# Building the edge-weight half of the one-hot value operand on ScalarE instead of VectorE for the later groups of the edge sort

A Trainium2 kernel in raw Bass, reviewed for correctness before it was run.

## The reference

~~~python
import numpy as np
import jax
import jax.numpy as jnp
def _softmax(x, axis=-1):
    return jax.nn.softmax(x, axis=axis)
def _gelu(x):
    return jax.nn.gelu(x, approximate=True)
def _silu(x):
    return jax.nn.silu(x)
def _sigmoid(x):
    return jax.nn.sigmoid(x)
def _layernorm(x, axis=-1, eps=1e-05):
    m = jnp.mean(x, axis=axis, keepdims=True)
    v = jnp.var(x, axis=axis, keepdims=True)
    return (x - m) / jnp.sqrt(v + eps)
def _scatter_add(tgt, idx, src, axis=0):
    return tgt.at[idx].add(src)
def _segment_sum(src, seg, n):
    return jax.ops.segment_sum(src, seg, n)
kernel_name = 'mk_gnn_ffn_d1_gnn_r8_68f33d'
def setup_inputs(seed: int=0):
    np.random.seed(seed)
    _w = jnp.asarray
    def _rec_inputs():
        import jax
        import jax.numpy as jnp
        _gk = jax.random.key(seed)
        x = -0.0003713 + 1 * jax.random.normal(jax.random.fold_in(_gk, 1), (6250, 256), jnp.float32)
        _s = jax.random.randint(jax.random.fold_in(_gk, 2), (50000,), 0, 6250, jnp.int32)
        _d = jax.random.randint(jax.random.fold_in(_gk, 3), (50000,), 0, 6250, jnp.int32)
        _loop = jnp.arange(6250, dtype=jnp.int32)
        src = jnp.concatenate([_s, _d, _loop])
        dst = jnp.concatenate([_d, _s, _loop])
        _o = jnp.argsort(dst, stable=True)
        src = src[_o]
        dst = dst[_o]
        edge_weight = jax.random.uniform(jax.random.fold_in(_gk, 12), (106250,), jnp.float32, 0.0, 0.999998)
        return (x, src, dst, edge_weight)
    x, src, dst, edge_weight = _rec_inputs()
    def _L0_gnn_setup():
        import jax, jax.numpy as jnp
        import numpy as np
        N = 6250
        E = 100000
        F_IN = 256
        F_OUT = 256
        key = jax.random.key(seed)
        k1, k2, k3, k4, k5, k6 = jax.random.split(key, 6)
        x = jax.random.normal(k1, (N, F_IN), dtype=jnp.float32)
        edge_index = jax.random.randint(k2, (2, E), 0, N, dtype=jnp.int64)
        edge_values = jax.random.uniform(k3, (E,), dtype=jnp.float32)
        s_w = float(np.sqrt(6.0 / (F_IN + F_OUT)))
        s_a = float(np.sqrt(6.0 / (F_OUT + 1)))
        W = jax.random.uniform(k4, (F_IN, F_OUT), dtype=jnp.float32, minval=-s_w, maxval=s_w)
        a1 = jax.random.uniform(k5, (F_OUT, 1), dtype=jnp.float32, minval=-s_a, maxval=s_a)
        a2 = jax.random.uniform(k6, (F_OUT, 1), dtype=jnp.float32, minval=-s_a, maxval=s_a)
        return {'x': x, 'edge_index': edge_index, 'edge_values': edge_values, 'W': W, 'a1': a1, 'a2': a2}
    _L0_gnn_all = _L0_gnn_setup()
    _L0_gnn_in = {k: v for k, v in _L0_gnn_all.items() if k in ('W', 'a1', 'a2')}
    del _L0_gnn_all
    def _L0_ffn_setup():
        import jax, jax.numpy as jnp
        import numpy as np
        DIM = 256
        H = 8
        D = 64
        G = 64
        INNER = H * D
        SCALE = D ** (-0.5)
        key = jax.random.key(seed)
        ks = jax.random.split(key, 12)
        B, N = (4, 2048)
        x = jax.random.normal(ks[0], (B, N, DIM), dtype=jnp.float32)
        s = lambda fan_in: 1.0 / np.sqrt(fan_in)
        W_fx = jax.random.normal(ks[1], (DIM, INNER), dtype=jnp.float32) * s(DIM)
        b_fx = jnp.zeros((INNER,), dtype=jnp.float32)
        W_x = jax.random.normal(ks[2], (DIM, INNER), dtype=jnp.float32) * s(DIM)
        b_x = jnp.zeros((INNER,), dtype=jnp.float32)
        A = jax.random.normal(ks[3], (G, D), dtype=jnp.float32)
        Q, _ = jnp.linalg.qr(A.T)
        W_slice = Q[:, :G].astype(jnp.float32)
        b_slice = jnp.zeros((G,), dtype=jnp.float32)
        W_q = jax.random.normal(ks[4], (D, D), dtype=jnp.float32) * s(D)
        W_k = jax.random.normal(ks[5], (D, D), dtype=jnp.float32) * s(D)
        W_v = jax.random.normal(ks[6], (D, D), dtype=jnp.float32) * s(D)
        W_out = jax.random.normal(ks[7], (INNER, DIM), dtype=jnp.float32) * s(INNER)
        b_out = jnp.zeros((DIM,), dtype=jnp.float32)
        temperature = jnp.ones((1, H, 1, 1), dtype=jnp.float32) * 0.5
        return {'x': x, 'W_fx': W_fx, 'b_fx': b_fx, 'W_x': W_x, 'b_x': b_x, 'W_slice': W_slice, 'b_slice': b_slice, 'W_q': W_q, 'W_k': W_k, 'W_v': W_v, 'W_out': W_out, 'b_out': b_out, 'temperature': temperature}
    _L0_ffn_all = _L0_ffn_setup()
    _L0_ffn_in = {k: v for k, v in _L0_ffn_all.items() if k in ('W_fx', 'b_fx', 'W_x', 'b_x', 'W_slice', 'b_slice', 'W_q', 'W_k', 'W_v', 'W_out', 'b_out', 'temperature')}
    del _L0_ffn_all
    return {'x': x, 'src': src, 'dst': dst, 'edge_weight': edge_weight, 'L0_gnn_W': _L0_gnn_in['W'], 'L0_gnn_a1': _L0_gnn_in['a1'], 'L0_gnn_a2': _L0_gnn_in['a2'], 'L0_ffn_W_fx': _L0_ffn_in['W_fx'], 'L0_ffn_b_fx': _L0_ffn_in['b_fx'], 'L0_ffn_W_x': _L0_ffn_in['W_x'], 'L0_ffn_b_x': _L0_ffn_in['b_x'], 'L0_ffn_W_slice': _L0_ffn_in['W_slice'], 'L0_ffn_b_slice': _L0_ffn_in['b_slice'], 'L0_ffn_W_q': _L0_ffn_in['W_q'], 'L0_ffn_W_k': _L0_ffn_in['W_k'], 'L0_ffn_W_v': _L0_ffn_in['W_v'], 'L0_ffn_W_out': _L0_ffn_in['W_out'], 'L0_ffn_b_out': _L0_ffn_in['b_out'], 'L0_ffn_temperature': _L0_ffn_in['temperature']}
def reference(x, src, dst, edge_weight, L0_gnn_W, L0_gnn_a1, L0_gnn_a2, L0_ffn_W_fx, L0_ffn_b_fx, L0_ffn_W_x, L0_ffn_b_x, L0_ffn_W_slice, L0_ffn_b_slice, L0_ffn_W_q, L0_ffn_W_k, L0_ffn_W_v, L0_ffn_W_out, L0_ffn_b_out, L0_ffn_temperature):
    import jax
    import jax.numpy as jnp
    def _L0_gnn_ref(x, edge_index, edge_values, W, a1, a2):
        import jax, jax.numpy as jnp
        import numpy as np
        N = 6250
        E = 100000
        F_IN = 256
        F_OUT = 256
        n = x.shape[0]
        row, col = (edge_index[0], edge_index[1])
        support = x @ W
        r_D = jax.nn.sigmoid(support @ a2)
        gated = r_D * support
        msg = gated[col] * edge_values[:, None]
        out = jax.ops.segment_sum(msg, row, num_segments=n)
        sumnorm = jax.ops.segment_sum(edge_values * r_D[col, 0], row, num_segments=n)
        out = out / sumnorm[:, None]
        l_D = jax.nn.softplus(out @ a1)
        out = jnp.maximum(out, 0.0) + l_D * jnp.minimum(out, 0.0)
        out = jax.nn.elu(out)
        return out
    def _L0_ffn_ref(x, W_fx, b_fx, W_x, b_x, W_slice, b_slice, W_q, W_k, W_v, W_out, b_out, temperature):
        import jax, jax.numpy as jnp
        import numpy as np
        DIM = 256
        H = 8
        D = 64
        G = 64
        INNER = H * D
        SCALE = D ** (-0.5)
        B, N, _ = x.shape
        fx_mid = (x @ W_fx + b_fx).reshape(B, N, H, D).transpose(0, 2, 1, 3)
        x_mid = (x @ W_x + b_x).reshape(B, N, H, D).transpose(0, 2, 1, 3)
        temp = jnp.clip(temperature, 0.1, 5.0)
        slice_weights = jax.nn.softmax((x_mid @ W_slice + b_slice) / temp, axis=-1)
        slice_norm = slice_weights.sum(axis=2)
        slice_token = jnp.einsum('bhnc,bhng->bhgc', fx_mid, slice_weights)
        slice_token = slice_token / (slice_norm[..., None] + 1e-05)
        q = slice_token @ W_q
        k = slice_token @ W_k
        v = slice_token @ W_v
        attn = jax.nn.softmax(jnp.einsum('bhgc,bhkc->bhgk', q, k) * SCALE, axis=-1)
        out_slice = jnp.einsum('bhgk,bhkc->bhgc', attn, v)
        out_x = jnp.einsum('bhgc,bhng->bhnc', out_slice, slice_weights)
        out_x = out_x.transpose(0, 2, 1, 3).reshape(B, N, INNER)
        return out_x @ W_out + b_out
    edge_index = jnp.stack([src, dst])
    x = x + _L0_gnn_ref(_layernorm(x, axis=-1), edge_index, edge_weight, L0_gnn_W, L0_gnn_a1, L0_gnn_a2)
    x = x + _L0_ffn_ref(_layernorm(x, axis=-1)[None], L0_ffn_W_fx, L0_ffn_b_fx, L0_ffn_W_x, L0_ffn_b_x, L0_ffn_W_slice, L0_ffn_b_slice, L0_ffn_W_q, L0_ffn_W_k, L0_ffn_W_v, L0_ffn_W_out, L0_ffn_b_out, L0_ffn_temperature)[0]
    return x
_drawn_inputs = setup_inputs
def setup_inputs(seed=0):
    import zlib
    import numpy as np
    out = dict(_drawn_inputs(seed))
    spreads = {'L0_ffn_b_fx': (0.0, 0.1),
     'L0_ffn_b_x': (0.0, 0.8),
     'L0_ffn_b_slice': (0.0, 2.0),
     'L0_ffn_b_out': (0.0, 0.1),
     'L0_ffn_temperature': (0.5, 0.6)}
    factors = {'L0_ffn_W_x': 8.0, 'L0_ffn_W_slice': 8.0, 'L0_ffn_W_q': 8.0, 'L0_ffn_W_k': 8.0}
    for name, (base, spread) in spreads.items():
        noise = np.random.default_rng([zlib.crc32(name.encode()), seed]).standard_normal(out[name].shape)
        drawn = base * np.exp(spread * noise) if base else spread * noise
        out[name] = jnp.asarray(drawn.astype(out[name].dtype))
    for name, factor in factors.items():
        out[name] = (out[name] * factor).astype(out[name].dtype)
    return out
~~~

## The kernel before

This version passed the check below.

Parts that the change does not touch are left out, as marked.

~~~python
import numpy as np
from contextlib import ExitStack
import concourse.bass as bass
from concourse import mybir
F32 = mybir.dt.float32
BF16 = mybir.dt.bfloat16
I32 = mybir.dt.int32
U8 = mybir.dt.uint8
ALU = mybir.AluOpType
ACT = mybir.ActivationFunctionType
AX = mybir.AxisListType
P = 128
N = 6250
F = 256
E = 106250
NB = -(-N // P)
TAIL = N - (NB - 1) * P
ECOL = E // P
EREST = E - ECOL * P
EC = -(-(ECOL + 1) // 32) * 32
TL = 19
KA = 3
HEAD = 2 * KA
NT1 = NB * HEAD
TS = TL - 2 - HEAD
TQ = TS + 2
T = NT1 + NB * TQ
OV = -(-(E // P + NB) // 2) * 2
PB = TL * P + P
LL = NB * PB + OV * P + (EC - ECOL) * P
SL = 18
RING = SL - 1
CH = 4
GC = 32
HC = GC // 2
RUN = 80
NG = EC // GC
HS = HC + 1
VB = 2 * NB
G1 = 6
G2 = 12
PER = 6
NPAIR = -(-NB // 2)
assert (G1 - 1) * PER >= NPAIR + 3
WG = 3
H = 8
G = 64
D = 64
HG = H * G
NP2 = H // 2
GW = F + 1
U = 8
Q = 7
assert NB % Q == 0
EPS = 1e-5
SCALE = float(D) ** -0.5
# ... lines 57 to 70 left out
def build(nc, x, src, dst, ew, W, a1, a2, W_fx, b_fx, W_x, b_x, W_slice, b_slice, W_q, W_k, W_v,
          W_out, b_out, temp, out, gtab, srt, ovs):
    with ExitStack() as ctx:
        def sb(name, shape, dt=F32):
            return ctx.enter_context(nc.sbuf_tensor(name, shape, dt))
        def sem(name):
            return ctx.enter_context(nc.semaphore(name))
        bank = [ctx.enter_context(nc.psum_tensor(f"bank{i}", [P, 512], F32)) for i in range(8)]
# ... lines 79 to 83 left out
        RW = max(SL * GW, 4736)
        SW = max((SL + 1) * P, 2308)
# ... lines 86 to 88 left out
        S = S_t[:, 0:(SL + 1) * P].rearrange("p (u r) -> p u r", r=P)
        class Carve:
            def __init__(self, t, at, end):
                self.t, self.at, self.end = t, at, end
            def __call__(self, n, dt=F32):
                v = self.t[:, self.at:self.at + n]
                self.at += n
                assert self.at <= self.end
                return v if dt == F32 else v.bitcast(dt)
        carve = Carve(big, NB * GW, 4 * NB * P)
        rowi = carve(EC, I32)
        coli = carve(EC, I32)
        packew = carve(2 * EC)
        packf, ewf = packew[:, 0:EC], packew[:, EC:2 * EC]
        hif = carve(EC)
        hib = carve(EC // 2, BF16)
# ... lines 105 to 136 left out
        carve = Carve(big, 0, NB * GW)
        hot_s = [carve(HC * RUN).rearrange("p (j s) -> p j s", s=RUN) for k in range(2)]
        hot_v = [carve(HC * VB).rearrange("p (j v b) -> p j v b", v=2, b=NB) for k in range(2)]
        def halved(t, j=HS):
            return t.rearrange("p (b h j) -> p b h j", h=2, j=j)
        flags = [carve(NB * HS, BF16) for k in range(2)]
        flags4 = [halved(t) for t in flags]
        folded = [carve(NB * HC // 2, BF16).rearrange("p (b h j) -> p b h j", h=2, j=HC // 2) for k in range(2)]
        reset = carve(NB * HS, BF16)
        run = carve(NB * HS, BF16)
        run4 = halved(run)
        reset2 = bank[3][:, 0:25 * HS]
        vals2 = bank[4][:, 0:2 * GC].rearrange("p (v j) -> p v j", j=GC)
        rank2 = bank[4][:, 2 * GC:3 * GC]
        buckets = halved(carve(NB * HC, BF16), HC)
        prod = carve(NB * HC, BF16)
        cntp = [carve(2 * NB, BF16).rearrange("p (h v b) -> p h v b", h=2, v=2) for k in range(2)]
        runs = [carve(2 * RUN)[0:VB, :] for k in range(2)]
# ... lines 155 to 195 left out
        padf = sb("padf", [P, 1])
        zcol = sb("zcol", [P, 1])
        a1b = sb("a1b", [P, F])
        Wxs = sb("Wxs", [P, 2, HG])
# ... lines 200 to 216 left out
        RI, ZD, ZA, EX, LG, LD, VA, LV, RS, NW, NM = range(11)
# ... lines 218 to 255 left out
        s_clear = sem("s_clear")
        s_zero = sem("s_zero")
        s_edge = sem("s_edge")
        s_zdma = sem("s_zdma")
        s_x = sem("s_x")
        s_w = sem("s_w")
        s_dve = sem("s_dve")
        s_act = sem("s_act")
        s_cnt = sem("s_cnt")
        s_pre = sem("s_pre")
        s_ctc = sem("s_ctc")
        s_slot = sem("s_slot")
        s_stage = sem("s_stage")
        s_scat = [sem(f"s_scat{k}") for k in range(2)]
        s_pack = sem("s_pack")
        s_flag = sem("s_flag")
        s_base = sem("s_base")
        s_bs = sem("s_bs")
        s_cp = sem("s_cp")
        s_tot = sem("s_tot")
        s_idx0 = sem("s_idx0")
        s_g1 = sem("s_g1")
        s_gr = sem("s_gr")
        s_prod = sem("s_prod")
        s_quad = sem("s_quad")
        s_hs = sem("s_hs")
        s_hv = sem("s_hv")
        s_put = sem("s_put")
        s_out = sem("s_out")
        s_run = sem("s_run")
        s_long = sem("s_long")
        s_longt = sem("s_longt")
        s_need = sem("s_need")
        s_slow = sem("s_slow")
        s_gen = sem("s_gen")
        s_srec = [sem(f"s_srec{k}") for k in range(4)]
        s_free = sem("s_free")
        s_ti = sem("s_ti")
        s_ge = sem("s_ge")
        s_gs = sem("s_gs")
        s_nov = sem("s_nov")
        s_off = sem("s_off")
        s_orec = sem("s_orec")
        s_oidx = sem("s_oidx")
        s_orow = sem("s_orow")
        s_oS = sem("s_oS")
        s_oseg = sem("s_oseg")
        s_oadd = sem("s_oadd")
        s_ovd = sem("s_ovd")
        s_ovs = sem("s_ovs")
        s_ov = [sem(f"s_ov{k}") for k in range(2)]
        s_ev = sem("s_ev")
        s_wxt = sem("s_wxt")
        s_wxc = sem("s_wxc")
        s_wxs = sem("s_wxs")
# ... lines 311 to 372 left out
        late += [(bfx, b_fx.rearrange("(o n) -> o n", o=1)), (bob, b_out.partition_broadcast(G))]
        for i, w in enumerate((W_q, W_k, W_v)):
            late += [(W3[k * G:(k + 1) * G, i, k * G:(k + 1) * G], w) for k in range(2)]
        LAST = NB - 1
# ... lines 377 to 382 left out
        def slot(b, u):
            return (b * TS + u) % RING if u < TS else SL - 1
        def S_slot(b, u):
            return slot(b, u) if u <= TS else SL
        def filled(b, u):
            return (b * TS + u) // RING + 1 + (NT1 + SL - 1 - slot(b, u)) // SL
        MARKS = (3, 7, TS, TQ - 1)
# ... lines 390 to 403 left out
        def S_freed(b, u):
            if u >= TS and b:
                return done(b - 1, u)
            return freed(b, u) if u <= TS else 0
        def after(b, lag, mark, own):
            return (s_seg, done(b + lag, mark)) if b + lag <= LAST else (own, b + lag - LAST)
        def turned_over(b):
            return after(b, 2, MARKS[0], s_rt)
# ... lines 412 to 418 left out
        SEEN = {t: NT1 + i + 1 for i, t in enumerate(built)}
# ... lines 420 to 424 left out
        STEPS = (0, KA, HEAD, TL - 2, TL - 1, TL)
# ... lines 426 to 428 left out
        def floor_of(g):
            return edge(0 if g < G1 else KA if g < G2 else HEAD)
        EARLY = NT1 - 14
        early = {g: tuple(max(0, EARLY * (g - G1 - 1 + i)) // (NG - G1 - 1) for i in range(2)) for g in range(G1, NG)}
        LAG, SLAG = 9, 5
        def share(g, late):
            lo, hi = (max(0, n - late) for n in early[g])
            cuts = [lo + (hi - lo) * i // 4 for i in range(5)]
            return [range(cuts[i], cuts[i + 1]) for i in range(4)]
        def run_bank(g):
            return bank[1 + 4 * (g % 2)] if g > G1 else bank[1]
        def quad_at(g):
            return run_bank(g)[:, F:F + P] if g > G1 else run_bank(g)[:, 2 * RUN:2 * RUN + 11 * GC]
        block = ctx.enter_context(nc.Block())
        @block.sync
        def _(sp):
            sp.wait_ge(s_clear, 1)
            for t, a in ((rowi, src), (coli, dst), (ewf, ew)):
                sp.dma_start(t[:, 0:ECOL], a[0:P * ECOL].rearrange("(p j) -> p j", p=P)).then_inc(s_edge, 16)
                sp.dma_start(t[0:EREST, ECOL:ECOL + 1],
# ... lines 449 to 464 left out
            store_g(LAST, 0)
            def heads(i, lo, hi, sem):
                for k in range(2):
                    d = srec[:, k, (i * NB + lo) * KA:(i * NB + hi) * KA].rearrange("p (b t) -> p b t", t=KA)
                    a = srt[k * LL + lo * PB:k * LL + hi * PB, :].rearrange("(b q) o -> b (q o)", q=PB)
                    sp.dma_start(d, a[:, i * KA * P:(i + 1) * KA * P].rearrange("b (p t) -> p b t", t=KA)).then_inc(sem, 16)
            sp.wait_ge(s_run, 32 * G1)
            heads(0, 0, CH, s_list[0])
            heads(0, CH, NB, s_list[1])
# ... lines 474 to 478 left out
            with sp.If_ne(slow, 0):
# ... lines 480 to 483 left out
                for k in range(2):
                    sp.wait_ge(s_scat[k], 32 * EC // 2)
            def lists(lo, hi, sem):
                for k in range(2):
                    d = srec[:, k, NT1 + lo * TQ:NT1 + hi * TQ].rearrange("p (b t) -> p b t", t=TQ)
                    a = srt[k * LL + lo * PB:k * LL + hi * PB, :].rearrange("(b q) o -> b (q o)", q=PB)[:, HEAD * P:TL * P]
                    sp.dma_start(d[:, :, 0:TS], a[:, 0:TS * P].rearrange("b (p t) -> p b t", t=TS)).then_inc(sem, 16)
# ... lines 491 to 532 left out
        def _(pool):
# ... lines 534 to 543 left out
            def send(g, h):
                k = g % 2
                if g == 0 and h == 0:
                    pool.wait_ge(s_zdma, 32)
                else:
                    pool.wait_ge(s_run, g * 32 + h * 16)
                pool.wait_ge(s_idx0, g + (1 + h))
                pool.wait_ge(s_out, g + 1)
                pool.sem_inc(s_tick, 1)
                pool.indirect_dma_start(
                    srt[:, :], bass.IndirectOffsetOnAxis(ap=idx[:, k, h:h + 1], axis=0),
                    runs[k][:, h * RUN:(h + 1) * RUN], None).then_inc(s_run, 16)
            def fetch1(lo, hi):
                for n in range(lo, hi):
                    if n in (0, CH * KA, NB * KA):
                        pool.wait_ge(s_idx, 1 + (n > 0) + (n > CH * KA))
# ... lines 560 to 563 left out
                    pool.indirect_dma_start(
                        rows[:, turn(n), :], None, gtab[:, :],
                        bass.IndirectOffsetOnAxis(ap=ring1[:, n:n + 1], axis=0)).then_inc(s_row[turn(n)], 16)
            for g in range(G1):
                for h in range(2):
                    send(g, h)
            for k in range(4):
                pool.wait_ge(s_gd[k], 16 * len(range(k, NB, 4)))
            for g in range(G1 + 1, NG):
                lo, hi = early[g]
                fetch1(lo, lo + 9)
                send(g - 1, 0)
                fetch1(lo + 9, lo + 13)
                send(g - 1, 1)
                fetch1(lo + 13, hi)
            fetch1(EARLY, EARLY + 4)
            send(NG - 1, 0)
# ... lines 581 to 585 left out
            def scatter(i, k, start=False):
                for n, t in enumerate((packf, ewf)):
                    if n == 1 or not start:
                        pool.wait_ge(s_scat[k], i * 32 * U + n * 16 * U)
                    if n == 1:
                        pool.sem_inc(s_tick, 1)
                        pool.tensor_scalar(ring_s[:, k, :], ring_s[:, k, :], LL, None, ALU.add)
                    else:
                        pool.tensor_copy(ring_s[:, k, :], sloti[:, ds((i * 2 + k) * U, U)])
                    pool.tensor_copy(ring_r[:, k, :], t[:, ds((i * 2 + k) * U, U)]).then_inc(s_stage, 1)
# ... lines 596 to 653 left out
        def _(dve):
# ... lines 655 to 657 left out
            v.memset(coli[:, ECOL:EC], 0)
            v.memset(ewf[:, ECOL:EC], 0.0).then_inc(s_clear, 1)
            v.memset(zeros, 0.0).then_inc(s_clear, 1)
            v.memset(res[:, LAST, :], 0.0).then_inc(s_clear, 1)
            v.memset(zcol[:, :], 0.0)
            v.memset(Ws2[:, :], 0.0).then_inc(s_zero, 1)
            v.memset(zrow, 0.0).then_inc(s_zs, 1)
# ... lines 665 to 671 left out
            step(v.tensor_copy(iotab, iota[:, :]))
            v.tensor_copy(buckets.rearrange("p b h j -> p b (h j)"), iotab[:, 0:NB].unsqueeze(2).broadcast_to([P, NB, GC]))
            v.tensor_scalar(iota1, iota[:, :], 1.0, None, ALU.add)
            for i in range(3):
# ... lines 676 to 678 left out
            v.tensor_copy(idx[:, 0, 0:1], firstd[0:VB, :]).then_inc(s_idx0, 1)
            for i, c in enumerate(STEPS):
                v.tensor_scalar(bound[0:VB, i:i + 1], firstd[0:VB, :], float(c * P), None, ALU.add)
            step(v.tensor_copy(startb[0:VB, 0, :], firstd[0:VB, :].broadcast_to([VB, 2])))
            step(v.tensor_tensor(startr[0:VB, :], firstd[0:VB, :], startb[0:VB, 0, 0:1], ALU.subtract))
            step(v.tensor_copy(startb[0:VB, 1, :], startr[0:VB, :].broadcast_to([VB, 2])))
            v.tensor_scalar(padf[:, :], iotap[:, :], float(TAIL), None, ALU.is_ge)
            dve.wait_ge(s_edge, 96)
            step(v.tensor_scalar(sloti, rowi, 7, None, ALU.logical_shift_right))
            step(v.tensor_scalar(tmpi, rowi, P - 1, None, ALU.bitwise_and))
            step(v.tensor_copy(hif, sloti))
            step(v.tensor_copy(hib, sloti))
            step(v.scalar_tensor_tensor(tmpi, coli, 7, tmpi, ALU.logical_shift_left, ALU.bitwise_or))
            v.tensor_copy(packf, tmpi).then_inc(s_pack, 1)
            def flag(g):
                k = g % 2
                if g >= 2:
                    dve.wait_ge(s_base, g - 1)
                step(v.tensor_tensor(flags4[k][:, :, :, 1:HS],
                                     hib[:, g * GC:(g + 1) * GC].rearrange("p (h j) -> p h j", h=2).unsqueeze(1)
                                     .broadcast_to([P, NB, 2, HC]),
                                     buckets, ALU.is_equal))
                v.tensor_tensor(folded[k], flags4[k][:, :, :, 1:HC // 2 + 1], flags4[k][:, :, :, HC // 2 + 1:HS],
                                ALU.add).then_inc(s_flag, 1)
            def values(g, h):
                k = g % 2
                if g:
                    dve.wait_ge(s_put, g * 2 + h - 1)
                for i, t in enumerate((packf, ewf)):
                    w = vals2[:, i, h * HC:(h + 1) * HC] if g > G1 + 1 else t[:, g * GC + h * HC:g * GC + (h + 1) * HC]
                    m = v.tensor_tensor(hot_v[h][:, :, i, :],
                                        flags4[k][:, :, h, 1:HS].rearrange("p b j -> p j b"),
                                        w.unsqueeze(2).broadcast_to([P, HC, NB]), ALU.mult)
                m.then_inc(s_hv, 1)
            def ranks(g):
                k = g % 2
                dve.wait_ge(s_bs, g + 1)
                if g <= G1 + 1:
                    step(v.tensor_tensor_scan(run, reset, flags[k], 0.0, ALU.mult, ALU.add))
                else:
                    for lo in range(0, 2 * NB, 25):
                        n = min(25, 2 * NB - lo) * HS
                        m = v.tensor_tensor_scan(run[:, lo * HS:lo * HS + n], reset2[:, 0:n], flags[k][:, lo * HS:lo * HS + n],
                                                 0.0, ALU.mult, ALU.add)
                    step(m)
            def counts(g):
                k = g % 2
                if g >= 2:
                    dve.wait_ge(s_tot, g)
                for h in range(2):
                    m = v.tensor_tensor(cntp[k][:, h, :, :],
                                        run4[:, :, h, HC:HS].rearrange("p b o -> p o b").broadcast_to([P, 2, NB]),
                                        flags4[k][:, :, h, 0:1].rearrange("p b o -> p o b").broadcast_to([P, 2, NB]),
                                        ALU.subtract)
                m.then_inc(s_cp, 1)
                v.tensor_tensor(halved(prod, HC), run4[:, :, :, 1:HS], flags4[k][:, :, :, 1:HS], ALU.mult).then_inc(s_prod, 1)
            def quad(g):
                at = rank2 if g > G1 + 1 else rankf[:, g * GC:(g + 1) * GC]
                dve.wait_ge(s_quad, g + 1)
                step(v.tensor_reduce(at, quad_at(g).rearrange("p (q j) -> p j q", j=GC), AX.X, ALU.add))
                if g > G1 + 1:
                    v.tensor_copy(rankf[:, g * GC:(g + 1) * GC], rank2)
            def hot(g, h):
                if g:
                    dve.wait_ge(s_put, g * 2 + h - 1)
                r = rank2[:, h * HC:(h + 1) * HC] if g > G1 + 1 else rankf[:, g * GC + h * HC:g * GC + (h + 1) * HC]
                v.tensor_tensor(hot_s[h], r.unsqueeze(2).broadcast_to([P, HC, RUN]),
                                iota1[:, 0:RUN].unsqueeze(1).broadcast_to([P, HC, RUN]), ALU.is_equal).then_inc(s_hs, 1)
            def place(g):
                k = g % 2
# ... lines 749 to 751 left out
                v.tensor_scalar(idx[:, k, 1:2], bank[2][0:VB, 1:2], edge(TL), floor_of(g), ALU.min, ALU.max)
                for n, at, least in ((G1, 5, KA), (G2, 6, HEAD)):
                    if g == n - 1:
                        v.tensor_scalar(part[0:VB, at:at + 1], bank[2][0:VB, 0:1], edge(least), None, ALU.is_lt)
# ... lines 756 to 769 left out
            def pair(g, i):
                if g <= G1:
                    gate(turn_of(g, i) - 2)
            flag(0)
# ... lines 774 to 794 left out
            v.tensor_tensor(bxr.rearrange("p (h g) -> p h g", g=G),
                            bank[3][0:3, :].rearrange("p (h g) -> p h g", g=G),
                            bsr[:, :].unsqueeze(1).broadcast_to([3, H, G]), ALU.add).then_inc(s_wxd, 1)
            def bias():
                step(v.tensor_tensor(bxr.rearrange("p (h g) -> p h g", g=G), bxr.rearrange("p (h g) -> p h g", g=G),
                                     tb[0:3, :].unsqueeze(2).broadcast_to([3, H, G]), ALU.mult))
# ... lines 801 to 837 left out
            def decode(r, low, ring, rows_, n):
# ... lines 839 to 841 left out
                v.tensor_scalar(ring, r, 7, None, ALU.logical_shift_right).then_inc(s_idx, 1)
            def decode1(lo, hi, i):
                dve.wait_ge(s_list[i], 32)
                decode(tmpi[:, lo:hi], lof1[:, lo:hi], ring1[:, lo:hi], srec[:, 0, lo:hi], sloti[:, lo:hi])
                dve.wait_ge(s_idx, i + 1)
            def select1(ns):
                for n in ns:
                    if n >= SL:
                        dve.wait_ge(s_seg, before(n))
                    v.tensor_scalar(S[:, turn(n), :], iota[:, :], lof1[:, n:n + 1], srec[:, 1, n:n + 1],
                                    ALU.is_equal, ALU.mult).then_inc(s_S, 1)
            for g in range(2, NG):
                tiles = share(g, SLAG) if g >= G1 else [()] * 4
                if g == G1 + 1:
                    for k in range(4):
                        dve.wait_ge(s_gd[k], 16 * len(range(k, NB, 4)))
                    decode1(0, CH * KA, 0)
                    step(v.tensor_copy(reset2, reset[:, 0:25 * HS]))
                ranks(g)
                pair(g, 0)
                counts(g)
                if g + 1 < NG:
                    flag(g + 1)
                place(g - 1)
                pair(g, 1)
                select1(tiles[0])
                if g > G1 + 1:
                    step(v.tensor_copy(vals2, packew.rearrange("p (v n) -> p v n", v=2)[:, :, g * GC:(g + 1) * GC]))
                values(g, 0)
                pair(g, 2)
                select1(tiles[1])
                values(g, 1)
                pair(g, 3)
                quad(g)
                hot(g, 0)
                select1(tiles[2])
                pair(g, 4)
                hot(g, 1)
                pair(g, 5)
                if g == 4:
                    bias()
                if g == G1 + 1:
                    decode1(CH * KA, NB * KA, 1)
                if g == G1 + 8:
                    decode1(NB * KA, NT1, 2)
                select1(tiles[3])
            place(NG - 1)
            select1(range(EARLY - SLAG, EARLY + 6))
            step(v.tensor_reduce(part[:, 0:1], rankf, AX.X, ALU.max))
            step(v.tensor_scalar(part[:, 1:2], part[:, 0:1], float(RUN), None, ALU.is_gt))
            step(v.tensor_scalar(part[0:VB, 2:3], bank[2][0:VB, 0:1], edge(TL), None, ALU.is_gt))
            step(v.tensor_tensor(part[0:VB, 1:2], part[0:VB, 1:2], part[0:VB, 2:3], ALU.max))
            for i in (5, 6):
                step(v.tensor_tensor(part[0:VB, 1:2], part[0:VB, 1:2], part[0:VB, i:i + 1], ALU.max))
            v.memset(part[:, 0:1], 0.0)
# ... lines 897 to 991 left out
            def decode2(c):
# ... lines 993 to 995 left out
                dve.wait_ge(s_idx, 4 + c)
            def select(b, lo, hi):
                for u in range(lo, hi):
                    n = (b % CH) * TQ + u
                    if S_freed(b, u):
# ... lines 1001 to 1133 left out
            v.tensor_tensor(Pm[0:G, 0, :], Pm[0:G, 0, :], bob, ALU.add).then_inc(s_mic, 1)
            def result(b, k, first):
                dve.wait_ge(s_o, b + 1)
                if not first:
                    dve.wait_ge(s_od[k], (b - k) * 8)
                v.tensor_tensor(ot[:, k, :], bank[4 + k][:, 0:F], feat(b), ALU.add).then_inc(s_os, 1)
            result(0, 0, True)
            result(1, 1, True)
            with dve.Fori(1, NB // 2) as i:
                for k in range(2):
                    result(i * 2 + k, k, False)
            result(LAST, 0, False)
        @block.scalar
        def _(act):
            a = nc.scalar
            a.preload_act_table_set("natural_log_exp_and_others")
            step = Chain(act, s_act)
            def guess(n, d, t, v):
                act.wait_ge(s_var, n)
                step(a.activation(t, v, ACT.Ln))
                a.activation(d, t, ACT.Exp, scale=-0.5).then_inc(s_rs0, 1)
            def front(g):
                k = g % 2
                act.wait_ge(s_base, g + 1)
                if g >= 2:
                    act.wait_ge(s_cp, g - 1)
                a.copy(flags4[k][:, :, :, 0], bank[0][:, 0:2 * NB].rearrange("p (b h) -> p b h", h=2)).then_inc(s_bs, 1)
            def runs_out(g):
                k = g % 2
                act.wait_ge(s_put, g * 2 + 2)
                if g >= 2:
                    act.wait_ge(s_run, g * 32 - 32)
                a.copy(runs[k], run_bank(g)[0:VB, 0:2 * RUN]).then_inc(s_out, 1)
            def xnorm(p):
                for b in blocks(p):
                    if p >= 2:
                        act.wait_ge(s_pt, p - 1)
                    a.activation(xn1[:, b % 4, :], res[:, b, :], ACT.Identity,
                                 bias=nmr[:, b:b + 1], scale=rstd[:, b:b + 1]).then_inc(s_xn, 1)
            def crossed1(p):
                w = len(blocks(p)) * F
                act.wait_ge(s_pt, p + 1)
                if p >= 2:
                    act.wait_ge(s_gm, (p - 1) * 2)
                a.copy(xT1[:, p % 2, 0:w], bank[6][:, 0:w]).then_inc(s_pc, 1)
            def gate(p):
                for k, b in enumerate(blocks(p)):
                    act.wait_ge(s_gm, b + 1)
                    if p >= 2:
                        act.wait_ge(s_gr, (p - 1) * 2)
                    a.activation(sm[:, k, p % 2 * 2:p % 2 * 2 + 1], bank[support_bank[b % 4]][:, F:GW], ACT.Exp,
                                 scale=-1.0).then_inc(s_gx, 1)
            def gated(p):
                for b in blocks(p):
                    act.wait_ge(s_gr, b + 1)
                    a.activation(Gt[:, b % 4, 0:F], bank[support_bank[b % 4]][:, 0:F], ACT.Identity, bias=zcol[:, 0:1],
                                 scale=Gt[:, b % 4, F:GW]).then_inc(s_gt, 1)
            def pair(g, i):
                n = turn_of(g, i)
# ... lines 1193 to 1207 left out
                        if 0 <= b < NB:
                            act.wait_ge(s_pd[b % 2], 16 * (b // 2 + 1))
                            act.dma_start(back[b % 3], ovs[:, b, :]).then_inc(s_back[b % 3], 16)
            front(0)
            front(1)
            for k in range(2):
                act.wait_ge(s_wxt, k + 1)
                a.copy(WxT[:, :, k * P:(k + 1) * P], bank[6 + k][:, :].rearrange("p (c n) -> p c n", n=P)).then_inc(s_wxc, 1)
            act.wait_ge(s_w, 16 * len(wloads))
            for i in range(3):
                m = a.copy(bxc3[:, :, i], bxc[:, :])
            m.then_inc(s_wxc, 1)
            runs_out(0)
            front(2)
            guess(1, rstd[:, :], lnv[:, :], nwt[:, :])
            act.wait_ge(s_rs, 1)
            xnorm(0)
            for g in range(2, G1 + 1):
                pair(g, 0)
                runs_out(g - 1)
                pair(g, 1)
                front(g + 1)
                for i in range(2, PER):
                    pair(g, i)
            for g in range(G1 + 1, NG):
                runs_out(g - 1)
                for i, ns in enumerate(share(g, LAG)):
                    evac(ns)
                    if i == 0 and g + 1 < NG:
                        front(g + 1)
            runs_out(NG - 1)
            evac(range(EARLY - LAG, NT1))
            def main(b):
                act.wait_ge(s_z1, b + 1)
                a.activation(col(EX), col(ZA), ACT.Exp).then_inc(s_l1, 1)
                act.wait_ge(s_l1, b * 2 + 1)
                a.activation(col(LG), col(EX), ACT.Ln, bias=1.0).then_inc(s_l1, 1)
                if b:
                    act.wait_ge(s_x1, b)
                a.activation(pos[:, :], ag[:, 0:F], ACT.Relu, scale=col(RI)).then_inc(s_rel, 1)
                act.wait_ge(s_l2, b + 1)
                a.activation(neg[:, :], neg[:, :], ACT.Exp, scale=col(LD)).then_inc(s_ex, 1)
                if b:
                    crossed(b - 1)
                if b >= 2:
                    expo(b - 2)
                step.n = 1
                step.loop = b
                guess(b + 2, col(RS), col(LV), col(VA))
                act.wait_ge(s_rs, b + 2)
                if b >= 3:
                    act.wait_ge(*summed(b - 3))
                a.activation(xn[:, b % 3, :], res[:, b, :], ACT.Identity,
                             bias=col(NM), scale=col(RS)).then_inc(s_xn, 1)
                if b >= 3:
                    keep(b - 3)
# ... lines 1264 to 1271 left out
            def keep(b):
                n = P if b < LAST else TAIL
                act.wait_ge(*summed(b))
                if n < P:
                    a.copy(swt[:, :, b * P + n:(b + 1) * P],
                           bank[7][:, :].rearrange("p (c n) -> p c n", n=P)[:, :, n:P])
                for c in range(NP2):
                    m = a.activation(swt[:, c, b * P:b * P + n], bank[7][:, c * P:c * P + n], ACT.Identity, bias=zcol[:, 0:1],
                                     accum_out=nacc[:, c, b:b + 1])
                m.then_inc(s_wc, 1)
# ... lines 1282 to 1295 left out
            for c in range(2, NP2):
                m = a.activation(Mn[:, c, :], bank[3][:, (c % 2) * F:(c % 2 + 1) * F], ACT.Identity, bias=zcol[:, 0:1],
                                 scale=nrm[:, 1, c:c + 1])
            m.then_inc(s_ma, 1)
            act.wait_ge(s_mid, 1)
# ... lines 1301 to 1306 left out
            act.wait_ge(s_mic, 5)
            a.activation(al[:, :, :], al[:, :, :], ACT.Exp, scale=SCALE).then_inc(s_mia, 1)
            act.wait_ge(s_mid, 7)
            a.copy(Pm[:, 2:4, :], bank[7][:, :].rearrange("p (c f) -> p c f", f=F)).then_inc(s_ma, 1)
# ... lines 1311 to 1319 left out
            load(LAST, 0, False)
        @block.tensor
        def _(pe):
            def mm(o, l, r, start=True, stop=True):
                return nc.tensor.matmul(o, l, r, start=start, stop=stop, skip_group_check=True)
            def above(g):
                k = g % 2
                pe.wait_ge(s_flag, g + 1)
                if g:
                    pe.wait_ge(s_bs, g)
                for j in range(HC // 2):
                    m = mm(bank[0][:, 0:VB], lowerb, folded[k][:, :, :, j], j == 0, j == HC // 2 - 1)
                m.then_inc(s_base, 1)
            def quads(g):
                pe.wait_ge(s_prod, g + 1)
                if g:
                    pe.wait_ge(s_out, g if g <= G1 else g - 1)
                o = quad_at(g)
                wide = o.shape[-1]
                for n in range(0, NB * GC, wide):
                    w = min(wide, NB * GC - n)
                    m = mm(o[:, 0:w], identb, prod[:, n:n + w], n == 0, n + wide >= NB * GC)
                m.then_inc(s_quad, 1)
            def put(g, h, lo=0, hi=HC):
                if lo == 0:
                    pe.wait_ge(s_hv, g * 2 + h + 1)
                    pe.wait_ge(s_hs, g * 2 + h + 1)
                for j in range(lo, hi):
                    m = mm(run_bank(g)[0:VB, h * RUN:(h + 1) * RUN], hot_v[h][:, j, :, :].rearrange("p v b -> p (v b)"),
                           hot_s[h][:, j, :], j == 0, j == HC - 1)
                if hi == HC:
                    m.then_inc(s_put, 1)
            def add(lo, hi, k, h):
                return mm(bank[2][0:VB, lo:hi], cntp[k][:, h, :, :].rearrange("p v b -> p (v b)"),
                          oneb[:, lo:hi], False, False)
            def total(g):
                k = g % 2
                fresh = g == 0
                pe.wait_ge(s_cp, g + 1)
                if g:
                    pe.wait_ge(s_idx0, g + 1)
                if not fresh:
                    add(1, 2, 1 - k, 1)
                if fresh:
                    for i in range(2):
                        mm(bank[2][0:VB, 0:2], identb[0:VB, 0:VB], startb[0:VB, i, :], i == 0, False)
                add(0, 2, k, 0)
                add(0, 1, k, 1).then_inc(s_tot, 1)
            def cross1(p):
                pe.wait_ge(s_xn, blocks(p)[-1] + 1)
                if p:
                    pe.wait_ge(s_pc, p)
                for k, b in enumerate(blocks(p)):
                    for c in range(2):
                        t = nc.tensor.transpose(bank[6][:, k * F + c * P:k * F + (c + 1) * P],
                                                xn1[:, b % 4, c * P:(c + 1) * P], ident[:, :])
                t.then_inc(s_pt, 1)
            def support(p):
                pe.wait_ge(s_pc, p + 1)
                for k, b in enumerate(blocks(p)):
                    if b >= 4:
                        pe.wait_ge(s_gt, b - 3)
# ... lines 1382 to 1425 left out
            put(1, 1)
            for g in range(2, G1 + 1):
                pair(g, 0)
                quads(g)
# ... lines 1430 to 1437 left out
                pair(g, 5)
            for g in range(G1 + 1, NG):
                tiles = share(g, LAG)
                segment1(tiles[0])
# ... lines 1442 to 1482 left out
            for c in (2, 3):
                mm(bank[c][:, :], zrow, Wxs[0:1, 0, :], True, False)
            def segment(b, lo, hi):
                for u in range(lo, hi):
                    if u < TS:
                        pe.wait_ge(s_row[slot(b, u)], 16 * filled(b, u))
                    elif u == TS:
                        pe.wait_ge(s_more, pe.value_load(neededi[0:1, 1, b:b + 1], min_val=16, max_val=16 * NB))
                    else:
                        pe.wait_ge(s_most, pe.value_load(neededi[0:1, 3, b:b + 1], min_val=16, max_val=16 * NB))
                    pe.wait_ge(s_S, SEEN[b, u])
# ... lines 1494 to 1516 left out
            def turn_weights(b):
# ... lines 1518 to 1521 left out
                for c in range(NP2):
                    nc.tensor.transpose(bank[7][:, c * P:(c + 1) * P], w[:, c * P:(c + 1) * P], ident[:, :])
            def sums(b, lo=0, hi=NP2):
                w = lg[:, b % 2, :]
                for c in range(lo, hi):
                    m = mm(bank[2 + c // 2][:, (c % 2) * F:(c % 2 + 1) * F], w[:, c * P:(c + 1) * P], xn[:, b % 3, :], False, False)
                if hi == NP2 and b + 4 > LAST:
                    m.then_inc(s_M, 1)
            segment(0, 0, TQ)
# ... lines 1531 to 1629 left out
_INS = ['x', 'src', 'dst', 'edge_weight', 'L0_gnn_W', 'L0_gnn_a1', 'L0_gnn_a2', 'L0_ffn_W_fx', 'L0_ffn_b_fx',
        'L0_ffn_W_x', 'L0_ffn_b_x', 'L0_ffn_W_slice', 'L0_ffn_b_slice', 'L0_ffn_W_q', 'L0_ffn_W_k', 'L0_ffn_W_v',
        'L0_ffn_W_out', 'L0_ffn_b_out', 'L0_ffn_temperature']
def kernel(**inputs):
# ... lines 1634 to 1639 left out
    for name in _INS:
        a = _np.ascontiguousarray(inputs[name])
        arrays[f"in_{name}_dram"] = a
        args.append(nc.dram_tensor(f"in_{name}_dram", a.shape, _mybir.dt.from_np(a.dtype), kind="ExternalInput").ap())
    out = nc.dram_tensor("out_0_dram", (N, F), F32, kind="ExternalOutput").ap()
    gtab = nc.dram_tensor("gated_rows_dram", (NB * P, GW), F32, kind="Internal").ap()
    srt = nc.dram_tensor("sorted_edges_dram", (2 * LL, 1), F32, kind="Internal").ap()
    ovs = nc.dram_tensor("overflow_sums_dram", (P, NB, GW), F32, kind="Internal").ap()
# ... lines 1648 to 1651 left out
~~~

## The change

For groups after `G1`, VectorE is the busy engine in the counting-sort loop, so the multiply that spreads edge weights over the one-hot block flags moves to ScalarE. A new `weighted` routine writes `hot_v[h][:, j, 1, :]` column by column as `Identity(flag * ew)`, eight columns before each quarter's `evac`. VectorE keeps only the packed-index half and copies only `packf` into `vals2`. A new semaphore `s_he` tells TensorE's `put` when each half's weights are ready.

~~~diff
--- before.py
+++ after.py
@@ -279,8 +279,9 @@
         s_prod = sem("s_prod")
         s_quad = sem("s_quad")
         s_hs = sem("s_hs")
         s_hv = sem("s_hv")
+        s_he = sem("s_he")
         s_put = sem("s_put")
         s_out = sem("s_out")
         s_run = sem("s_run")
         s_long = sem("s_long")
@@ -703,9 +704,9 @@
             def values(g, h):
                 k = g % 2
                 if g:
                     dve.wait_ge(s_put, g * 2 + h - 1)
-                for i, t in enumerate((packf, ewf)):
+                for i, t in enumerate((packf, ewf)[0:1 if g > G1 else 2]):
                     w = vals2[:, i, h * HC:(h + 1) * HC] if g > G1 + 1 else t[:, g * GC + h * HC:g * GC + (h + 1) * HC]
                     m = v.tensor_tensor(hot_v[h][:, :, i, :],
                                         flags4[k][:, :, h, 1:HS].rearrange("p b j -> p j b"),
                                         w.unsqueeze(2).broadcast_to([P, HC, NB]), ALU.mult)
@@ -865,9 +866,9 @@
                 place(g - 1)
                 pair(g, 1)
                 select1(tiles[0])
                 if g > G1 + 1:
-                    step(v.tensor_copy(vals2, packew.rearrange("p (v n) -> p v n", v=2)[:, :, g * GC:(g + 1) * GC]))
+                    step(v.tensor_copy(vals2[:, 0, :], packf[:, g * GC:(g + 1) * GC]))
                 values(g, 0)
                 pair(g, 2)
                 select1(tiles[1])
                 values(g, 1)
@@ -1157,8 +1158,20 @@
                 act.wait_ge(s_base, g + 1)
                 if g >= 2:
                     act.wait_ge(s_cp, g - 1)
                 a.copy(flags4[k][:, :, :, 0], bank[0][:, 0:2 * NB].rearrange("p (b h) -> p b h", h=2)).then_inc(s_bs, 1)
+            def weighted(g, lo, hi):
+                k = g % 2
+                for n in range(lo, hi):
+                    h, j = divmod(n, HC)
+                    if n == lo:
+                        act.wait_ge(s_flag, g + 1)
+                    if j == 0 or n == lo:
+                        act.wait_ge(s_put, g * 2 + h - 1)
+                    m = a.activation(hot_v[h][:, j, 1, :], flags4[k][:, :, h, 1 + j], ACT.Identity, bias=zcol[:, 0:1],
+                                     scale=ewf[:, g * GC + n:g * GC + n + 1])
+                    if j == HC - 1:
+                        m.then_inc(s_he, 1)
             def runs_out(g):
                 k = g % 2
                 act.wait_ge(s_put, g * 2 + 2)
                 if g >= 2:
@@ -1231,8 +1244,9 @@
                     pair(g, i)
             for g in range(G1 + 1, NG):
                 runs_out(g - 1)
                 for i, ns in enumerate(share(g, LAG)):
+                    weighted(g, i * 8, i * 8 + 8)
                     evac(ns)
                     if i == 0 and g + 1 < NG:
                         front(g + 1)
             runs_out(NG - 1)
@@ -1343,8 +1357,10 @@
             def put(g, h, lo=0, hi=HC):
                 if lo == 0:
                     pe.wait_ge(s_hv, g * 2 + h + 1)
                     pe.wait_ge(s_hs, g * 2 + h + 1)
+                    if g > G1:
+                        pe.wait_ge(s_he, (g - G1 - 1) * 2 + h + 1)
                 for j in range(lo, hi):
                     m = mm(run_bank(g)[0:VB, h * RUN:(h + 1) * RUN], hot_v[h][:, j, :, :].rearrange("p v b -> p (v b)"),
                            hot_s[h][:, j, :], j == 0, j == HC - 1)
                 if hi == HC:
~~~

## The check

The check is the build for the chip, then a run in the instruction-level simulator with its race detector on. The run must end, and the outputs must be finite and agree with the reference within bounds. The ways it can end:

A. it passes
B. a data race: two accesses to the same memory (SBUF, PSUM or DRAM) that nothing orders, a PSUM bank conflict among them
C. a semaphore race: a wait that different increments can meet, or an increment or clear that is not ordered with a wait and can change what the wait sees
D. deadlock or hang: instructions wait on each other for ever, whether the build finds the cycle, the simulator stops, or the run times out
E. NaN or inf turns up in an output or on the way
F. wrong values: finite, but they differ from the reference by more than the check allows
G. a read of memory that was never written or still holds another tile's data, or an access out of bounds
H. the build refuses the kernel: no space, an operand or instruction that the hardware rules do not allow, or a check of the builder such as low-precision accumulation
I. the chip stops the program with an error

## The review, before the run

Constants: `NB`=49, `NG`=26, `HC`=16, `HS`=17, `G1`=6. The new path covers g=7..25.

**Coverage and counts: safe.** `weighted(g, i * 8, i * 8 + 8)` for i=0..3 covers n=0..31, so h=0 and h=1 each get j=0..15. `s_he` rises at n=15 and n=31, two per group. `put` waits `(g - G1 - 1) * 2 + h + 1`, which is 1 and 2 for g=7 and 37 and 38 for g=25. There is one producer and one consumer, so no increment is ambiguous.

**`hot_v` reuse: safe.** `weighted` waits `s_put >= g * 2 + h - 1`, meaning `put(g-1, h)` is done. `runs_out(g - 1)` on ScalarE has already waited `2g`. VectorE writes index 0 and ScalarE index 1, which are disjoint bytes. TensorE waits on both `s_hv` and `s_he`.

**Inputs: safe.** `s_flag >= g + 1` covers the flag writes of group g. Because VectorE waited `s_edge` before any flag, it also covers the loaded `ewf`. Columns 830 and 831 were cleared beforehand. `values` for g=7 reads `packf` directly, and from g=8 it reads only `vals2[:, 0, :]`.

**Numerics and operand rules: safe.** A flag is 0 or 1, and the Trainium skill page "ScalarE: Activation LUTs" describes `func(scale * in + bias)` with per-partition operands. The result is `ew` or 0. The `[P, 49]` shapes match.

**Deadlock: not fully closable.** `weighted` adds no new stall on ScalarE, since its waits are already met. TensorE now depends on ScalarE's position, however. `put(g,0)` needs `front(g+1)` and `evac` of the first quarter to be past. `put(g,1)` needs `evac` of the third quarter to be past. This works if TensorE runs `above(g+1)` before `put(g,0)` and its third quarter of segments before `put(g,1)`. The order of the waits on the other engines suggests that, but those lines are not shown.

**`flags4[k]` reuse: least trust.** Until now the columns 1..16 of `flags` were read only by VectorE, apart from TensorE's use through `folded`. The next writer of the same buffer, `flag(g+2)`, is VectorE too. Its only guard is `dve.wait_ge(s_base, g - 1)`. For `flag(g+2)` that is `s_base >= g+1`, so `above(g)` is done. VectorE's own `step` waits covered the old readers. ScalarE is now a reader too, through `flags4[k][:, :, h, 1 + j]`, and `flag` gained no wait.

Take g=7, k=1. `flag(9)` is issued in VectorE's iteration 8, before `place(7)` and before `values(8, 0)`. The waits ahead of it give these bounds:
- `ranks(8)` waits `s_bs >= 9`, which is `front(8)`. ScalarE issues `front(8)` at i == 0, after `weighted(7, 0, 8)` only.
- `counts(8)` waits `s_tot >= 8`, which is `total(7)`. That depends on `counts(7)` and `place(6)`, not on `put(7, 1)`, unless TensorE's program order puts `total` last.
- `hot(7, 1)` waits `s_put >= 14`, which is `put(6, 1)`.
- `quad(7)` waits `quads(7)`, whose only wait on ScalarE is `s_out >= 6`.
- In general, the last `select1` of iteration g has n near `e_hi - 6`. It needs the segment 18 tiles earlier, near `e_hi - 24`. TensorE's own tiles for iteration g begin near `e_lo - 9`, about the same point, so this reaches roughly the end of iteration g-1.

The first wait that proves `weighted(7, 24, 32)` finished is `s_put >= 16` in `values(8, 1)`, after `flag(9)` has been written. So ScalarE's reads for n=8..31 of group 7 and VectorE's rewrite of the same buffer appear unordered, and this repeats each group up to 23. In time ScalarE may usually win, but the detector asks for an order. A VectorE wait on `s_he` in `flag` would close it. The remaining escape is `total(g)` sitting after `put(g, 1)` on TensorE, which is unlikely because `counts(g+1)` would then stall on it.

Chances: A 17%, B 66%, C 2%, D 11%, E 1%, F 1%, G 1%, H 1%, I 0%.

Forecast: B

## The result

The version failed with a data race.

~~~text
RaceCondition: Single-core race (core 0)
WRITE(big) without proper synchronization with prior op READ(big) which is Activation instruction #204, but this WRITE is only synchronized with Activation instructions through #203.
Prior Instruction I-12084 : ACT Activation wait:S[s_put]>=13 out=[dt.float32@big_set+3393:[[25088, 128], [1, 49]]] in=[dt.bfloat16@big_set+13067:[[50176, 128], [34, 49]], dt.float32@zcol_set:[[1, 128], [1, 1]], dt.float32@big_set+15321:[[25088, 128], [1, 1]], 0] func=ActivationFunctionType.Identity 
Current Instruction I-6496 : DVE TensorTensor wait:S[s_base]>=8 out=[dt.bfloat16@big_set+13059:[[50176, 128], [17, 98], [1, 16]]] in=[dt.bfloat16@big_set+33794:[[50176, 128], [0, 49], [1, 32]], dt.bfloat16@big_set+19624:[[50176, 128], [1, 1568]]] op=AluOpType.is_equal  update:S[s_dve]++1
~~~

## The repair

A later version passed the same check. Against the failing version:

~~~diff
--- before.py
+++ after.py
@@ -689,18 +689,20 @@
             step(v.tensor_scalar(tmpi, rowi, P - 1, None, ALU.bitwise_and))
             step(v.tensor_copy(hif, sloti))
             step(v.tensor_copy(hib, sloti))
             step(v.scalar_tensor_tensor(tmpi, coli, 7, tmpi, ALU.logical_shift_left, ALU.bitwise_or))
             v.tensor_copy(packf, tmpi).then_inc(s_pack, 1)
             def flag(g):
                 k = g % 2
                 if g >= 2:
                     dve.wait_ge(s_base, g - 1)
+                if g - 2 > G1:
+                    dve.wait_ge(s_he, (g - 2 - G1) * 2)
                 step(v.tensor_tensor(flags4[k][:, :, :, 1:HS],
                                      hib[:, g * GC:(g + 1) * GC].rearrange("p (h j) -> p h j", h=2).unsqueeze(1)
                                      .broadcast_to([P, NB, 2, HC]),
                                      buckets, ALU.is_equal))
                 v.tensor_tensor(folded[k], flags4[k][:, :, :, 1:HC // 2 + 1], flags4[k][:, :, :, HC // 2 + 1:HS],
                                 ALU.add).then_inc(s_flag, 1)
             def values(g, h):
                 k = g % 2
                 if g:
~~~

## Why

The change gave `flags` a second engine as reader and left the guard on its writer as it was.

**The two accesses.** `carve` starts at 0 in `big`. `hot_s` takes 2·16·80 = 2560 words and `hot_v` takes 2·16·98 = 3136, so `flags[0]` starts at word 5696. `flags[1]` follows 49·17 = 833 words later, at word 6529, which is bf16 element 13058.

The prior instruction reads bf16 elements from 13067 with step 34. That is `flags4[1][:, :, 0, 9]`, so h = 0 and j = 8. Its wait `S[s_put]>=13` is `g * 2 + h - 1` with g = 7. Its output, 2560 + 8·98 + 49 = 3393, is `hot_v[0][:, 8, 1, :]`. Its scale, 15089 + 7·32 + 8 = 15321, is `ewf` column 232. It is therefore the first instruction of `weighted(7, 8, 16)`.

The current instruction writes from 13059 in 98 runs of 16 elements. That is `flags4[1][:, :, :, 1:HS]`, and its wait `S[s_base]>=8` is `dve.wait_ge(s_base, g - 1)` with g = 9. It is `flag(9)`, issued in VectorE's trip g = 8 by `flag(g + 1)`. Both groups are odd, so both use `flags[1]`, and the read columns lie inside the written runs.

**The missing order.** `s_base >= 8` means `above(7)` is done, so TensorE has finished with `folded[1]`. In the printed code before the change, VectorE did all the reads of columns 1 to 16 of `flags`, and its own `step` waits protected them. Now `a.activation(hot_v[h][:, j, 1, :], flags4[k][:, :, h, 1 + j], ...)` reads them on ScalarE, and nothing in `flag` waits for that engine.

The nearest order VectorE has comes from `ranks(8)`, which waits `s_bs >= 9`, the increment of `front(8)`. ScalarE issues `front(8)` at i == 0 of trip g = 7, after `weighted(7, 0, 8)`. In the printed code the next ScalarE instruction, apart from its two waits, is the read at n = 8. This fits the message: synchronized through #203, while the read is #204. That #203 is the copy in `front(8)` is inferred from this adjacency.

So n = 0..7 of group 7 are ordered and n = 8..31 are not. By the same printed code the pattern should return for later groups, up to `flag(25)` over group 23; the tool reports only one pair, and parts of the other engines' code are not printed.

The waits that would prove the reads complete come too late. `values(8, 0)` waits `s_put >= 15` and `values(8, 1)` waits `s_put >= 16`, and both stand after `flag(9)` in trip g = 8.

**The repair.** Two lines were added, and both belong to the fault:
- `if g - 2 > G1:` selects g ≥ 9. The buffer then last held a group that `weighted` handles, group 7 or later.
- `dve.wait_ge(s_he, (g - 2 - G1) * 2)` waits for 2 at g = 9. `s_he` reaches 2 when ScalarE finishes n = 31 of group 7. At g = 25 it waits for 34, which is the end of group 23.

This is a cure and not a way to quiet the check, because the writer now waits on the completion of ScalarE's last read of the buffer it overwrites. `flag(8)` needs no such wait, since group 6 is still built by VectorE alone. The repaired version passed, so the extra dependence of VectorE on ScalarE closes no cycle.

The evidence does not settle how often the write would overtake the reads in time, nor what the wait costs in speed.

## On a chip

The hazard is real: the Trainium skill page "Trainium Architecture — The Big Picture" says the engines run in parallel and synchronize only through semaphores, and no semaphore orders these two. If VectorE got ahead, ScalarE would multiply group 7's edge weights, in the columns it had not yet read, by group 9's flags, and by the code those weights could land in wrong blocks. Whether chip timing would let that happen is not run.

## The review in hindsight

The review was right in letter and cause. The deciding step was to ask who had read columns 1..16 of `flags` before, and to see that "`flag` gained no wait" while ScalarE became a reader.

It then took g = 7 and bounded the order VectorE has at `flag(9)` wait by wait. That gave `front(8)` as the last ordered ScalarE point and n = 8..31 as the exposed reads. The tool named n = 8 of group 7 against `flag(9)`. The proposed wait on `s_he` in `flag` is the repair.

One remark had no support: "In time ScalarE may usually win" rests on no timing. The dismissal of `total(g)` standing after `put(g, 1)` was also a judgement of likelihood, since a stall is not a proof; the tool's report settled that such an order did not exist here.

## What to carry to other kernels

When work moves from one engine to another, list every buffer the moved instruction reads as well as those it writes. For each, find the next writer and check whether the order within the old engine, here from its own waits, was its only protection. Producer-to-consumer semaphores such as `s_he` into `put` do not by themselves cover the reuse of the inputs; the writer must be ordered after the new reader's last read, by its own wait on that reader's increment or by an earlier wait that implies it. With two alternating buffers, work out with real numbers which group's reads the wait must cover, and check that the wait stands before the overwrite in code order.
